# A change to a kernel

A Trainium2 kernel in raw Bass. Each change is traced through the code before it is run; then its result is given, and at the end why.

## The inputs

From the reference program:

~~~python
kernel_name = 'mk_prb_d1_jaxref_r8_8ea115'
_drawn_inputs = setup_inputs
def setup_inputs(seed: int=0):
    np.random.seed(seed)
    _w = jnp.asarray
    def _L0_attn_setup():
        import jax, jax.numpy as jnp
        import numpy as np
        N_EMBD = 128
        N_HEAD = 16
        HEAD_DIM = N_EMBD // N_HEAD
        LATENT_DIM = N_EMBD // 2
        B, T = (4, 256)
        key = jax.random.key(seed)
        ks = jax.random.split(key, 5)
        def init(k, fan_in, fan_out):
            bound = 1.0 / np.sqrt(fan_in)
            return jax.random.uniform(k, (fan_in, fan_out), jnp.float32, -bound, bound)
        return {'x': jax.random.normal(ks[0], (B, T, N_EMBD), jnp.float32), 'Wc_down': init(ks[1], N_EMBD, LATENT_DIM), 'Wq_up': init(ks[2], LATENT_DIM, N_EMBD), 'Wkv_up': init(ks[3], LATENT_DIM, 2 * HEAD_DIM), 'Wc_proj': init(ks[4], N_EMBD, N_EMBD)}
    _L0_attn_in = _L0_attn_setup()
    def _L0_ffn_setup():
        import jax, jax.numpy as jnp
        import numpy as np
        B, S, D, F, E, NS, K = (2, 128, 128, 512, 8, 8, 2)
        FS = F // NS
        key = jax.random.key(seed)
        ks = jax.random.split(key, 8)
        scale = 0.02
        return {'hidden_states': jax.random.normal(ks[0], (B, S, D), jnp.float32), 'gate_W': jax.random.normal(ks[1], (E, D), jnp.float32) * scale, 'w1_e': jax.random.normal(ks[2], (E, D, F), jnp.float32) * scale, 'w3_e': jax.random.normal(ks[3], (E, D, F), jnp.float32) * scale, 'w2_e': jax.random.normal(ks[4], (E, F, D), jnp.float32) * scale, 'w1_s': jax.random.normal(ks[5], (NS, D, FS), jnp.float32) * scale, 'w3_s': jax.random.normal(ks[6], (NS, D, FS), jnp.float32) * scale, 'w2_s': jax.random.normal(ks[7], (NS, FS, D), jnp.float32) * scale}
    _L0_ffn_in = _L0_ffn_setup()
    _d = {'L0_attn_x': _L0_attn_in['x'], 'L0_attn_Wc_down': _L0_attn_in['Wc_down'], 'L0_attn_Wq_up': _L0_attn_in['Wq_up'], 'L0_attn_Wkv_up': _L0_attn_in['Wkv_up'], 'L0_attn_Wc_proj': _L0_attn_in['Wc_proj'], 'L0_ffn_gate_W': _L0_ffn_in['gate_W'], 'L0_ffn_w1_e': _L0_ffn_in['w1_e'], 'L0_ffn_w3_e': _L0_ffn_in['w3_e'], 'L0_ffn_w2_e': _L0_ffn_in['w2_e'], 'L0_ffn_w1_s': _L0_ffn_in['w1_s'], 'L0_ffn_w3_s': _L0_ffn_in['w3_s'], 'L0_ffn_w2_s': _L0_ffn_in['w2_s']}
    _x0 = _d['L0_attn_x']
    _d['L0_attn_x'] = jax.random.normal(jax.random.fold_in(jax.random.key(seed), 1), (8, 512, 128), dtype=_x0.dtype)
    del _x0
    return _d
def setup_inputs(seed=0):
    import zlib
    import numpy as np
    out = dict(_drawn_inputs(seed))
    spreads = {}
    factors = {'L0_attn_Wc_down': 2.803,
     'L0_attn_Wq_up': 8.0,
     'L0_attn_Wkv_up': 2.872,
     'L0_attn_Wc_proj': 2.883,
     'L0_ffn_gate_W': 8.0,
     'L0_ffn_w1_e': 8.0,
     'L0_ffn_w3_e': 8.0,
     'L0_ffn_w2_e': 8.0,
     'L0_ffn_w1_s': 8.0,
     'L0_ffn_w3_s': 8.0,
     'L0_ffn_w2_s': 8.0}
    for name, (base, spread) in spreads.items():
        noise = np.random.default_rng([zlib.crc32(name.encode()), seed]).standard_normal(out[name].shape)
        drawn = base * np.exp(spread * noise) if base else spread * noise
        out[name] = jnp.asarray(drawn.astype(out[name].dtype))
    for name, factor in factors.items():
        out[name] = (out[name] * factor).astype(out[name].dtype)
    return out
~~~

## The kernel

This version passes the check below. Parts that the changes do not touch are left out, as marked.

~~~python
from contextlib import ExitStack
import concourse.bass as bass
from concourse import mybir
F32 = mybir.dt.float32
BF16 = mybir.dt.bfloat16
U32 = mybir.dt.uint32
I32 = mybir.dt.int32
ALU = mybir.AluOpType
ACT = mybir.ActivationFunctionType
AX = mybir.AxisListType
P = 128
D = 128
LAT = 64
HEADS, HD = 16, 8
GROUPS = 4
HG = HEADS // GROUPS
TB = 4
T = TB * P
B = 8
NT = B * TB
N = NT * P
EXPERTS, TOPK = 8, 2
F = 512
FC = F // P
EPS = 1e-5
SCALE = HD ** -0.5
NEVER = -3.0e38
ROUTED = 0.5 * 0.5
# ... lines 29 to 36 stand in the diff
STACKED = MROW + PARTS
PAYLOAD = 3 + PARTS
PCOL = {0: 0, 1: 512, 3: 896, 2: 1024}
PCOLS = 1280
A_BANKS = [(3, 0, 1), (3, 1, 1), (3, 2, 1), (3, 3, 1), (2, 0, 1), (2, 1, 1), (2, 2, 1), (2, 3, 1),
           (1, 0, 2), (1, 2, 2), (0, 0, 4)]
B_BANKS = [(h, 1, (0,)) for h in range(HG)] + [(h, 1, (1, 3)) for h in range(HG)] + [(0, 2, (2,)), (2, 2, (2,))]
NA, NB = len(A_BANKS), len(B_BANKS)
# ... lines 45 to 101 stand in the diff
    return 0 if isinstance(b, int) and b == 0 else each * b + (first - each)
def sequences(eng, run):
    run(0, FIRST)
    with eng.Fori(1, B - 1) as b:
        run(b, MID)
    run(B - 1, LAST)
def build(nc, x, Wc_down, Wq_up, Wkv_up, Wc_proj, gate_W, w1_e, w3_e, w2_e, w1_s, w3_s, w2_s, out):
# ... lines 109 to 118 stand in the diff
        def bank(name, shape):
            return ctx.enter_context(nc.psum_tensor(name, shape, F32))
        def sem(name):
            return ctx.enter_context(nc.semaphore(name))
        ring = bank("ring", [P, RING, 512])
        pvb = bank("pvb", [P, 512])
        gb = bank("gb", [P, 512])
# ... lines 126 to 136 stand in the diff
        wproj = sb("wproj", [P, D])
        gw = sb("gw", [EXPERTS, D])
        gwT = sb("gwT", [P, EXPERTS])
        ident = sb("ident", [P, P])
        ident16 = sb("ident16", [P, P], BF16)
        never = sb("never", [P, P], BF16)
        earlier = sb("earlier", [P, P], BF16)
        ones16 = sb("ones16", [P, P], BF16)
# ... lines 145 to 172 left out
        row_hot = sb("row_hot", [P, 2, TOPK, P], BF16)
        col_hot = sb("col_hot", [P, 2, TOPK, TILES], BF16)
        loaded = sb("loaded", [P, 2, TOPK, PAYLOAD, TILES], BF16)
        ids = sb("ids", [P, TILES], U32)
        gates = sb("gates", [P, TILES])
        experts_f = sb("experts_f", [1, TILES])
        experts = sb("experts", [1, TILES], I32)
        ids_now = sb("ids_now", [P, PER], U32)
        gates_now = sb("gates_now", [P, PER])
        latT = sb("latT", [P, T])
        qparts = sb("qparts", [P, PARTS, T], BF16)
        qleft = sb("qleft", [P, T])
        qst = sb("qst", [P, HEADS, T], BF16)
# ... lines 186 to 196 left out
        y = sb("y", [P, TB, D])
        yT = sb("yT", [P, T])
        xs = sb("xs", [P, 3, D])
        xsT = sb("xsT", [P, 2, P])
# ... lines 201 to 207 stand in the diff
        spare = probT[:].rearrange("p a h c -> p (a h c)")
        xn = spare[:, 0:N].rearrange("p (t d) -> p t d", d=D)
        NE = NT * EXPERTS
        room = [spare[:, N + NE * i:N + NE * (i + 1)] for i in range(14)]
        (lshift, lexp, probs, same, first, probs2, second, weight, cumul, rank, thresh, restart, picked,
         mask_room) = room
        mask16 = mask_room.bitcast(BF16)[:, 0:NE]
        grid = spare[0:1, N + 14 * NE:N + 14 * NE + TILES * EXPERTS]
        assert N + 14 * NE + TILES * EXPERTS <= 2 * HG * PCOLS
        q_dram = nc.dram_tensor("q_scratch", (PARTS, HEADS, HD, T), BF16, kind="Internal").ap()
# ... lines 218 to 220 left out
        s_w = [sem(f"weights_loaded_{e}") for e in range(1 + EXPERTS)]
        s_small = sem("small_weights_loaded")
        s_zero = sem("buffers_zeroed")
# ... lines 224 to 245 left out
        s_table = sem("table_ready")
        s_ids = sem("ids_ready")
        s_lat = sem("latent_ready")
        s_q1 = sem("query_first_part")
        s_q = sem("query_parts_ready")
        s_qst0 = sem("query_parts_stored")
        s_qst = sem("query_stack_loaded")
# ... lines 253 to 257 left out
        s_mT = sem("maxima_turned")
        s_mst = sem("maxima_stored")
        s_m = [sem(f"maxima_loaded_{g}") for g in range(GROUPS)]
        s_b = sem("b_scored")
        s_exp = sem("b_exped")
        s_pv = sem("heads_summed")
        s_hraw = sem("heads_saved")
        s_y = sem("heads_normed")
        s_yT = sem("yT_ready")
# ... lines 267 to 281 stand in the diff
        s_accs = sem("acc_saved")
        s_res = sem("result_ready")
        s_rl = [sem(f"routed_rows_loaded_{k}") for k in range(2)]
# ... lines 285 to 288 left out
        def misc_use(b, kind, item):
            return before(b, MISC_FIRST, MISC_MID) + misc_at[kind][item]
        def units(b):
# ... lines 292 to 299 stand in the diff
            x_tiles = x.rearrange("b (t p) d -> b p t d", p=P)
            out_tiles = out.rearrange("b (t p) d -> b p t d", p=P)
            for c in range(B):
                sp.dma_start(x_all[:, TB * c:TB * c + TB, :], x_tiles[c]).then_inc(s_xl[c], 16)
            sp.dma_start(gw[:], gate_W).then_inc(s_small, 16)
            sp.wait_ge(s_zero, 1)
# ... lines 306 to 309 left out
            for c in range(B):
                sp.wait_ge(s_norm, c + 1)
                rows = xn_dram[c * T:(c + 1) * T, :].rearrange("(t p) d -> p t d", p=P)
                sp.dma_start(rows, xn[:, TB * c:TB * c + TB, :]).then_inc(s_xnst, 16)
            sp.dma_start(xn_dram[N:N + P, :], zeros[:]).then_inc(s_xnst, 16)
            for e in range(EXPERTS):
                sp.dma_start(w1[:, 1 + e, :], w1_e[e]).then_inc(s_w[1 + e], 16)
                sp.dma_start(w3[:, 1 + e, :], w3_e[e]).then_inc(s_w[1 + e], 16)
                sp.dma_start(w2[:, 1 + e, :, :], w2_e[e].rearrange("(c p) d -> p c d", p=P)).then_inc(s_w[1 + e], 16)
# ... lines 319 to 341 stand in the diff
                        if c < B:
                            if c >= 2:
                                sp.wait_ge(s_merged, c - 1)
                            rows = r_dram[c * T:(c + 1) * T, :].rearrange("(t p) d -> p t d", p=P)
                            sp.dma_start(rbuf[:, c % 2, :].rearrange("p (t d) -> p t d", d=D), rows).then_inc(s_rl[c % 2], 16)
                        if 2 <= c < B + 1:
                            sp.wait_ge(s_merged, c - 1)
                            sp.dma_start(out_tiles[c - 2], x_all[:, TB * (c - 2):TB * (c - 1), :]).then_inc(s_out, 16)
                    sp.wait_ge(s_res, B)
                    sp.dma_start(out_tiles[B - 1], x_all[:, TB * (B - 1):TB * B, :]).then_inc(s_out, 16)
# ... lines 352 to 354 left out
        def _(pe):
            def transposes(of, eye, where, done):
                for t in range(TB):
                    last = nc.tensor.transpose(where(t), of(t), eye)
                last.then_inc(done, 1)
            def do(b, kind, item):
# ... lines 361 to 370 left out
                elif what == "keys":
                    for t in range(TB):
                        last = nc.tensor.matmul(misc[:, t * 2 * HD:(t + 1) * 2 * HD], latT[:, t * P:(t + 1) * P],
                                                wkv[:], start=(t == 0), stop=True, skip_group_check=True)
                    last.then_inc(s_misc, 1)
                elif what == "kstack":
# ... lines 377 to 384 stand in the diff
                    elif past[0] == "a":
                        pe.wait_ge(s_amax, A_ALL * b + NA * past[1] + past[2] + 1)
# ... lines 387 to 395 stand in the diff
                               lambda t: misc16[0:PARTS * HG, t * P:(t + 1) * P], s_misc)
                elif what == "pv":
                    pv(b, kind, item[1])
                elif what == "heads":
                    pe.wait_ge(s_hraw, GROUPS * b + item[1] + 1)
# ... lines 401 to 410 left out
                elif what == "g":
                    n = item[1]
                    pe_wait(s_gfree, units(b) + n)
                    if n < FC:
                        nc.tensor.matmul(gb[:], w1[:, 0, n * P:(n + 1) * P], xnT[:, bass.ds(b * T, T)], start=True,
# ... lines 416 to 426 stand in the diff
                    if n < FC:
                        nc.tensor.matmul(ub[:], w3[:, 0, n * P:(n + 1) * P], xnT[:, bass.ds(b * T, T)], start=True,
# ... lines 429 to 469 stand in the diff
                    if i == 0:
                        pe.wait_ge(s_spare, 1)
# ... lines 472 to 505 stand in the diff
                        w = T - s * P
                        nc.tensor.matmul(o[:, col:col + w], kst[0:STACKED, s * P:(s + 1) * P],
                                         qst[0:STACKED, HG * g + h, s * P:T], start=(col == 0), stop=False,
                                         skip_group_check=True)
                        col += w
                if len(key_tiles) * n == 1:
                    diagonal, eye = o[:, 0:P], ident16[:]
                else:
                    eye = ident16[:].unsqueeze(1).broadcast_to([P, 2, P])
                    diagonal = (o.rearrange("p (c w) -> p c w", w=P)[:, 0:4:3, :] if n == 1 else
                                o.rearrange("p (n c) -> p n c", n=2)[:, :, 0:P])
                nc.tensor.matmul(diagonal, never[:], eye, start=False, stop=True, skip_group_check=True).then_inc(s_b, 1)
            def pv(b, kind, g):
# ... lines 519 to 522 left out
                for s in range(TB):
                    for h in range(HG):
                        c = PCOL[s]
                        last = nc.tensor.matmul(pvb[32 * h:32 * h + 32, s * P:T], vaug[:, s, :],
# ... lines 527 to 532 left out
            def logits(c):
                pe.wait_ge(s_xnT, c + 1)
                for t in range(TB * c, TB * c + TB):
                    last = nc.tensor.matmul(pvb[:, t * EXPERTS:(t + 1) * EXPERTS], xnT[:, t * P:(t + 1) * P], gwT[:],
# ... lines 537 to 548 left out
            logits(B - 1)
            def sequence(b, kind):
                if kind == FIRST:
# ... lines 552 to 561 stand in the diff
            act.dma_start(w1[:, 0, :].rearrange("p (n f) -> p n f", n=8), w1_s.rearrange("n d f -> d n f")).then_inc(s_w[0], 16)
            act.dma_start(w3[:, 0, :].rearrange("p (n f) -> p n f", n=8), w3_s.rearrange("n d f -> d n f")).then_inc(s_w[0], 16)
            act.dma_start(w2[:, 0, :, :], w2_s.rearrange("n f d -> (n f) d").rearrange("(c p) d -> p c d", p=P)).then_inc(s_w[0], 16)
            for c in range(B):
                act.wait_ge(s_turn, c + 1)
                nc.scalar.copy(xnT[:, c * T:(c + 1) * T], (gb, ub)[c % 2][:]).then_inc(s_xnT, 1)
            def filled(b, kind, item):
                act.wait_ge(s_misc, misc_use(b, kind, item) + 1)
            def drained(s, n):
                act.wait_ge(s, n)
                act.sem_inc(s_free, 1)
            def do(b, kind, item):
# ... lines 574 to 590 left out
                elif what == "b":
# ... lines 592 to 594 left out
                    if i == 0:
                        if kind == FIRST and g == 0:
                            act.wait_ge(s_place, 1)
                            act.wait_ge(s_xnst, 16 * (B + 1))
                        if kind != FIRST or g >= 2:
                            act.wait_ge(s_pv, GROUPS * b + max(g - 1, 0))
# ... lines 601 to 607 stand in the diff
                    act.wait_ge(s_pv, GROUPS * b + g + 1)
                    if g:
                        act.wait_ge(s_misc, misc_use(b, kind, ("heads", g - 1)) + 1)
                    nc.scalar.copy(hraw[:], pvb[:]).then_inc(s_hraw, 1)
# ... lines 612 to 615 left out
                elif what == "out":
                    act.wait_ge(s_accfull, b + 1)
                    nc.scalar.copy(accs[:], acc[:]).then_inc(s_accs, 1)
                elif what == "g":
                    n = item[1]
                    act.wait_ge(s_g, units(b) + n + 1)
                    if kind != FIRST or n >= 2:
                        act.wait_ge(s_gfree, units(b) + max(n - 1, 0))
# ... lines 624 to 644 stand in the diff
            sequences(act, sequence)
        @block.vector
        def _(dve):
            count = {"local": 0, "base": 0}
            def link(ins):
                count["local"] += 1
                ins.then_inc(s_dve, 1)
                dve.wait_ge(s_dve, count["base"] + count["local"])
            def filled(b, kind, item):
                dve.wait_ge(s_misc, misc_use(b, kind, item) + 1)
# ... lines 655 to 662 left out
            def choose():
# ... lines 664 to 683 left out
                tt(by_expert(mask16).rearrange("p e t -> p t e"), by_token(first), by_token(second), ALU.add).then_inc(s_mask, 1)
            def place():
                numbers = count_f[:, 0:NT].unsqueeze(1).broadcast_to([P, EXPERTS, NT])
# ... lines 687 to 693 stand in the diff
                dve.sem_inc(s_spare, 1)
                link(tt(by_expert(same), spread(by_expert(cumul)[:, :, NT - 1], NT), by_expert(thresh), ALU.is_gt))
                link(nc.vector.tensor_reduce(tiles_of[:], by_expert(same), AX.X, ALU.add))
                link(nc.vector.tensor_tensor_scan(out=tile_end[:], data0=restart[:, 1:1 + EXPERTS], data1=tiles_of[:],
# ... lines 698 to 729 left out
            def slot(i):
# ... lines 731 to 734 left out
                for k in range(TOPK):
                    ins = nc.vector.tensor_scalar(col_hot[:, i % 2, k, :], count_f[:, 0:TILES], col_f[:, k, i:i + 1], None,
                                                  ALU.is_equal)
                link(ins)
                dve.sem_inc(s_hot, 1)
                tt(loaded[:, i % 2, 0], col_hot[:, i % 2, 0, :].unsqueeze(1).broadcast_to([P, PAYLOAD, TILES]),
# ... lines 741 to 749 stand in the diff
                link(nc.vector.tensor_scalar(col[:, 2], col[:, 2], pad_minus[:], pad_row[:], ALU.mult, ALU.add))
                link(tt(col[:, 0], col[:, 0], col[:, 2], ALU.add))
                link(nc.vector.tensor_copy(ids[:], col[:, 0]))
                link(tt(col[:, 3], col[:, 3], col[:, 4], ALU.add))
                link(tt(gates[:], col[:, 3], col[:, 5], ALU.add))
                dve.sem_inc(s_table, 1)
            def do(b, kind, item):
# ... lines 757 to 759 left out
                elif what == "place":
                    place()
                elif what == "slot":
                    slot(item[1])
                elif what == "table":
# ... lines 765 to 772 stand in the diff
                    dve.sem_inc(s_free, 1)
                    link(nc.vector.tensor_copy(qparts[:, 1, :], qleft[:]))
                    tt(qparts[:, 2, :], qleft[:], qparts[:, 1, :], ALU.subtract).then_inc(s_q, 1)
                elif what == "keys":
# ... lines 777 to 786 left out
                elif what == "a":
                    _, g, i = item
                    t, h0, n = A_BANKS[i]
# ... lines 790 to 805 stand in the diff
                    link(nc.vector.tensor_copy(mT[:], misc16[0:PARTS * HG, 0:T]))
                    dve.sem_inc(s_free, 1)
                    dve.sem_inc(s_mT, 1)
                elif what == "heads":
# ... lines 810 to 818 left out
                elif what == "u":
                    n = item[1]
                    if kind != FIRST or n:
                        dve.wait_ge(s_h, units(b) + n)
                    dve.wait_ge(s_th, units(b) + n + 1)
                    nc.vector.scalar_tensor_tensor(out=ga[:], in0=th[:, n % 2, :], scalar=1.0, in1=gb[:], op0=ALU.add,
                                                   op1=ALU.mult).then_inc(s_gfree, 1)
                elif what == "mul":
# ... lines 827 to 838 stand in the diff
                    dve.wait_ge(s_rl[c % 2], 16 * (c // 2 + 1))
                    rows = x_all[:, TB * c:TB * c + TB, :].rearrange("p t d -> p (t d)")
                    tt(rows, rows, rbuf[:, c % 2, :], ALU.add).then_inc(s_merged, 1)
                elif what == "out":
# ... lines 843 to 846 left out
                    tt(rows, rows, misc[:], ALU.add).then_inc(s_res, 1)
                    dve.wait_ge(s_res, b + 1)
                    dve.sem_inc(s_free, 1)
            def sequence(b, kind):
                count["base"] = before(b, links[FIRST], links[MID]) + links["ahead"]
                count["local"] = 0
# ... lines 853 to 859 stand in the diff
                for t in range(TB * c, TB * c + TB):
                    last = nc.vector.bn_stats(stats[:, t, :], x_all[:, t, :])
                link(last)
                for t in range(TB * c, TB * c + TB):
                    last = nc.vector.bn_aggr(meanvar[:, t, :], stats[:, t, :])
# ... lines 865 to 869 left out
            for c in range(B):
                dve.wait_ge(s_rstd, c // 4 + 1)
                for t in range(TB * c, TB * c + TB):
                    last = nc.vector.tensor_scalar(xn[:, t, :], x_all[:, t, :], meanvar[:, t, 0:1], rstd[:, t:t + 1],
# ... lines 874 to 883 left out
        def _(pool):
            for t in (wdown, wq, wkv, zeros):
                last = nc.gpsimd.memset(t[:], 0.0)
# ... lines 887 to 915 left out
            def do(b, kind, item):
                what = item[0]
                if what == "slot":
                    i = item[1]
                    pool.wait_ge(s_hot, i + 1)
                    nc.gpsimd.tensor_tensor(loaded[:, i % 2, 1], col_hot[:, i % 2, 1, :].unsqueeze(1).broadcast_to([P, PAYLOAD, TILES]),
                                            payload[:, 1, i, :].unsqueeze(2).broadcast_to([P, PAYLOAD, TILES]),
                                            ALU.mult).then_inc(s_madep, 1)
                elif what == "ids":
                    pool.wait_ge(s_ids, b)
                    pool.sem_inc(s_apart, 1)
                    for j in range(3):
# ... lines 928 to 940 stand in the diff
                    nc.gpsimd.indirect_dma_start(r_dram, bass.IndirectOffsetOnAxis(ids_now[:, j:j + 1], 0), ys[:, j % 3, :],
                                                 None, compute_op=ALU.add).then_inc(s_scat, 16)
            def sequence(b, kind):
                for item in items[kind]:
                    do(b, kind, item)
                if kind == FIRST:
                    pool.wait_ge(s_xnst, 16 * (B + 1))
# ... lines 948 to 965 left out
~~~

## The check

Each version is built for the chip and then run in the instruction-level simulator with its race detector on. The run must end, and the outputs must be finite and agree with the reference within bounds. A version can fail by a data race, a semaphore race, a deadlock, NaN or inf, wrong values, a read of memory that it has not written, or a refusal by the build. The simulator fills memory that was never written with NaN and refuses most reads of bytes that still belong to an earlier tile. The race detector takes semaphore waits and drains, with what follows from them, as order. Queue order serves between TensorE's matmuls and transposes, except in the row-tile case below; on another engine it does not order a compute instruction's write after an earlier compute instruction's read, whatever the distance. It also counts as data races, when nothing orders them, two engines on one PSUM bank and 32-partition quadrant, reads included; two matmuls from different row tiles of one tiling mode into one bank and quadrant; and two Pool instructions in which different Q7 cores both read or both write the same 16 partitions, the cores being counted from each operand's start partition. A wait on an engine's compute instruction covers its earlier compute instructions. Most reads of SBUF or PSUM bytes last written under another tensor's name are refused, padding included.

## Change 1, to the kernel above

~~~diff
--- before.py
+++ after.py
@@ -29,8 +29,9 @@
 SHARED = 0.5 * 0.5 / 8
 TILES = N * TOPK // P + EXPERTS
 MIDDLE = B - 2
-PER = TILES // MIDDLE
-assert PER * MIDDLE == TILES
+PER = 11
+REST = TILES - PER * MIDDLE
+assert 0 < REST <= PER
 PAD = N
 PARTS = 3
 MROW = 96
@@ -45,57 +46,63 @@
 RING = 2
 A_ALL, B_ALL = GROUPS * NA, GROUPS * NB
 FIRST, MID, LAST = "first", "middle", "last"
-UNITS = {FIRST: FC, MID: FC + PER, LAST: FC}
+SHARE = {FIRST: 0, MID: PER, LAST: REST}
+UNITS = {kind: FC + SHARE[kind] for kind in SHARE}
+PACE = {FIRST: dict(first=14, group=13, turn=14.5, b=20.5, pv=35, heads=37.5, early=3, end=96),
+        MID: dict(first=11, group=13, turn=14.5, b=20.5, pv=35, heads=37.5, early=4, end=92),
+        LAST: dict(first=11, group=11, turn=12.5, b=18.5, pv=31, heads=33.5, early=4, end=82)}
 def plan(kind):
+    pace = PACE[kind]
     at = []
     def put(time, *item):
         at.append((time, len(at), item))
-    put(0, "latent")
-    put(2, "query")
-    put(4, "keys")
-    put(9, "kstack")
+    put(0.5, "latent")
+    put(1.7, "query")
+    put(3, "keys")
+    put(6, "kstack")
     for g in range(GROUPS):
+        start = pace["first"] + pace["group"] * g
         for i in range(NA):
-            put(16 + NA * g + i, "a", g, i)
-        put(29 + NA * g, "maxima", g)
+            put(start + pace["group"] * i / NA, "a", g, i)
+        put(start + pace["group"] * (NA - 0.9) / NA, "split", g)
+        put(start + pace["turn"], "maxima", g)
         for i in range(NB):
-            put(37 + NA * g + i, "b", g, i)
-        put(51 + NA * g, "pv", g)
-        put(54 + NA * g, "heads", g)
-    put(92, "turn")
-    put(96 if kind == MID else 110.5, "project")
-    units = UNITS[kind]
-    span = 108 / units
+            put(start + pace["b"] + pace["group"] * i / NB, "b", g, i)
+        put(start + pace["pv"], "pv", g)
+        put(start + pace["heads"], "heads", g)
+    last = pace["first"] + pace["group"] * (GROUPS - 1) + pace["heads"]
+    put(last + 2, "turn")
+    put(max(last + 4, pace["end"] - 0.5), "project")
+    units, early = UNITS[kind], pace["early"]
+    def due(n):
+        return (pace["first"] * n / early if n <= early else
+                pace["first"] + (pace["end"] - pace["first"]) * (n - early) / (units - early))
     for n in range(units):
-        put(span * n, "g", n)
+        span = due(n + 1) - due(n)
+        put(due(n), "g", n)
         if n + 1 >= FC and n + 1 < units:
-            put(span * (n + 0.25), "xs", n + 1)
-        if n > FC:
-            put(span * (n + 0.25), "hturn", n - 1)
-        put(span * (n + 0.5), "u", n)
+            put(due(n) + 0.25 * span, "xs", n + 1)
+        put(due(n) + 0.5 * span, "u", n)
         if n:
-            put(span * (n + 0.75), "fin", n - 1)
-        put(span * (n + 0.8), "mul", n)
-    if units > FC:
-        put(109, "hturn", units - 1)
-    put(110, "fin", units - 1)
+            put(due(n) + 0.75 * span, "fin", n - 1)
+        put(due(n) + 0.8 * span, "mul", n)
+    put(due(units) - 0.6, "fin", units - 1)
     if kind == FIRST:
-        put(12, "choose")
-        put(13, "prefix")
-        put(14, "place")
+        put(11, "choose")
+        put(12, "prefix")
+        put(13, "place")
         for i in range(NT):
-            put(22 + 2.6 * i, "slot", i)
-        put(107, "table")
-    if kind == MID:
-        put(8, "ids")
+            put(16 + 2.3 * i, "slot", i)
+        put(92, "table")
+    else:
+        put(5, "ids")
     if kind == LAST:
         for c in range(B):
-            put(84 + 3 * c, "merge", c)
-    put(111, "out")
+            put(pace["end"] - 1 - B + c, "merge", c)
+    put(200, "out")
     return [item for _, _, item in sorted(at)]
 def uses_misc(item):
-    return item[0] in ("latent", "query", "keys", "kstack", "maxima", "heads", "turn", "xs", "out") or (
-        item[0] == "fin" and item[1] >= FC)
+    return item[0] in ("latent", "query", "keys", "kstack", "maxima", "heads", "turn", "out")
 def places(items, wanted):
     return {item: n for n, item in enumerate(i for i in items if wanted(i))}
 def before(b, first, each):
@@ -109,10 +116,9 @@
     items = {kind: plan(kind) for kind in (FIRST, MID, LAST)}
     misc_at = {kind: places(items[kind], uses_misc) for kind in items}
     MISC_FIRST, MISC_MID = len(misc_at[FIRST]), len(misc_at[MID])
-    ring_items = [i for i in items[MID] if i[0] in ("a", "b")]
-    ring_at = {item: n for n, item in enumerate(ring_items)}
-    assert len(ring_items) % RING == 0
-    assert all([i for i in items[kind] if i[0] in ("a", "b")] == ring_items for kind in items)
+    ring_items = {kind: [i for i in items[kind] if i[0] in ("a", "b")] for kind in items}
+    ring_at = {kind: {item: n for n, item in enumerate(ring_items[kind])} for kind in items}
+    assert (A_ALL + B_ALL) % RING == 0
     with ExitStack() as ctx:
         def sb(name, shape, dt=F32):
             return ctx.enter_context(nc.sbuf_tensor(name, shape, dt))
@@ -126,11 +132,13 @@
         ub = bank("ub", [P, 512])
         acc = bank("acc", [P, 512])
         misc = bank("misc", [P, 512])
-        turned = bank("turned", [P, 512])
+        slotb = bank("slotb", [P, 512])
         misc16 = misc[:].bitcast(BF16)
-        w1 = sb("w1", [P, 1 + EXPERTS, F])
-        w3 = sb("w3", [P, 1 + EXPERTS, F])
+        w13 = sb("w13", [P, 1 + EXPERTS, 2, F])
+        w1, w3 = w13[:, :, 0, :], w13[:, :, 1, :]
         w2 = sb("w2", [P, 1 + EXPERTS, FC, D])
+        w13_now = sb("w13_now", [P, 2, 2, F])
+        w2_now = sb("w2_now", [P, 2, FC, D])
         wdown = sb("wdown", [P, P])
         wq = sb("wq", [P, P])
         wkv = sb("wkv", [P, 2 * HD])
@@ -201,7 +209,6 @@
         th = sb("th", [P, 2, F])
         ga = sb("ga", [P, F])
         hid = sb("hid", [P, 2, F])
-        hT = sb("hT", [P, 2, F])
         ys = sb("ys", [P, 3, D])
         accs = sb("accs", [P, T])
         rbuf = sb("rbuf", [P, 2, TB * D])
@@ -267,15 +274,16 @@
         s_misc = sem("misc_filled")
         s_free = sem("misc_read")
         s_xs = [sem(f"slot_rows_gathered_{k}") for k in range(3)]
+        s_xt = sem("slot_rows_turning")
         s_xsT = sem("slot_rows_turned")
         s_g = sem("g_ready")
         s_th = sem("tanh_done")
         s_gfree = sem("g_read")
         s_u = sem("u_ready")
         s_h = sem("hidden_ready")
-        s_hread = sem("hidden_read")
-        s_ht = sem("hidden_turned")
-        s_hT = sem("turned_bank_read")
+        s_fin = sem("units_finished")
+        s_w13 = [sem(f"expert_in_weights_staged_{k}") for k in range(2)]
+        s_w2 = [sem(f"expert_out_weights_staged_{k}") for k in range(2)]
         s_ys = sem("slot_result_ready")
         s_scat = sem("routed_rows_added")
         s_accfull = sem("acc_ready")
@@ -292,8 +300,12 @@
             return before(b, UNITS[FIRST], UNITS[MID])
         def tiles(b):
             return PER * b - PER
-        def scores_out(item):
-            return ring[:, ring_at[item] % RING, :]
+        def staged(b, j):
+            return 16 * (((PER + 1 - j % 2) // 2) * (b - 1) + j // 2 + 1)
+        def gathered(b, j):
+            return 16 * (((PER + 2 - j % 3) // 3) * (b - 1) + j // 3 + 1)
+        def scores_out(kind, item):
+            return ring[:, ring_at[kind][item] % RING, :]
         block = ctx.enter_context(nc.Block())
         @block.sync
         def _(sp):
@@ -319,23 +331,56 @@
             def wait(s, n):
                 sp.wait_ge(s, n)
                 sp.sem_inc(s_apart, 1)
-            def sequence(b, kind):
-                wait(s_q, b + 1)
-                sp.dma_start(q_dram.rearrange("i h d t -> (h d) i t"), qparts[:]).then_inc(s_qst0, 16)
-                wait(s_qst0, 16 * (b + 1))
-                if kind != FIRST:
-                    wait(s_b, B_ALL * b)
-                else:
-                    wait(s_zero, 2)
-                for i in range(PARTS):
-                    for j in range(PARTS):
-                        row = (i * PARTS + j) * HD
-                        sp.dma_start(qst[row:row + HD, :, :], q_dram[i].rearrange("h d t -> d h t")).then_inc(s_qst, 16)
-                for g in range(GROUPS):
+            def stage_in(b, j):
+                wait(s_u, units(b) + (FC + j - 1 if j >= 2 else 0))
+                e = sp.value_load(experts[0:1, bass.ds(tiles(b) + j, 1)], min_val=0, max_val=EXPERTS - 1)
+                sp.dma_start(w13_now[:, j % 2], w13[:, e + 1]).then_inc(s_w13[j % 2], 16)
+                return e
+            def stage_out(b, j, e):
+                wait(s_fin, units(b) + (FC + j - 1 if j >= 2 else 0))
+                sp.dma_start(w2_now[:, j % 2], w2[:, e + 1]).then_inc(s_w2[j % 2], 16)
+            def do(b, kind, item):
+                what = item[0]
+                if what == "latent" and kind != FIRST:
+                    for j in range(2):
+                        expert[j] = stage_in(b, j)
+                elif what == "query":
+                    wait(s_q, b + 1)
+                    sp.dma_start(q_dram.rearrange("i h d t -> (h d) i t"), qparts[:]).then_inc(s_qst0, 16)
+                    wait(s_qst0, 16 * (b + 1))
+                    if kind != FIRST:
+                        wait(s_b, B_ALL * b)
+                    else:
+                        wait(s_zero, 2)
+                    for i in range(PARTS):
+                        for j in range(PARTS):
+                            row = (i * PARTS + j) * HD
+                            sp.dma_start(qst[row:row + HD, :, :], q_dram[i].rearrange("h d t -> d h t")).then_inc(s_qst, 16)
+                    if kind != FIRST:
+                        for j in range(2):
+                            stage_out(b, j, expert[j])
+                elif what == "u" and item[1] >= FC:
+                    j = item[1] - FC
+                    if j + 2 < SHARE[kind]:
+                        expert[j % 2] = stage_in(b, j + 2)
+                elif what == "fin" and item[1] >= FC:
+                    j = item[1] - FC
+                    if j + 2 < SHARE[kind]:
+                        stage_out(b, j + 2, expert[j % 2])
+                elif what == "maxima":
+                    g = item[1]
                     wait(s_mT, GROUPS * b + g + 1)
                     sp.dma_start(m_dram[g].rearrange("i h t -> (i h) t"), mT[:]).then_inc(s_mst, 16)
                     wait(s_mst, 16 * (GROUPS * b + g + 1))
                     sp.dma_start(qst[MROW:STACKED, HG * g:HG * g + HG, :], m_dram[g]).then_inc(s_m[g], 16)
+            expert = [None, None]
+            def sequence(b, kind):
+                for item in items[kind]:
+                    do(b, kind, item)
+                if kind == FIRST:
+                    for e in range(1, 1 + EXPERTS):
+                        sp.wait_ge(s_w[e], 48)
+                    sp.wait_ge(s_table, 1)
                 if kind == LAST:
                     sp.wait_ge(s_scat, 16 * (1 + TILES))
                     for c in range(B + 2):
@@ -377,8 +422,8 @@
                     pe.wait_ge(s_krows, b + 1)
                     transposes(lambda t: krows[:, t, :], ident16[:], lambda t: misc16[:, t * P:(t + 1) * P], s_misc)
                 elif what in ("a", "b"):
-                    k = ring_at[item]
-                    past = ring_items[k - RING]
+                    k = ring_at[kind][item]
+                    past = ring_items[kind][k - RING]
                     if k < RING:
                         if kind != FIRST:
                             pe.wait_ge(s_exp, B_ALL * b)
@@ -387,9 +432,9 @@
                     else:
                         pe.wait_ge(s_exp, B_ALL * b + NB * past[1] + past[2] + 1)
                     if what == "a":
-                        scores_a(b, item)
+                        scores_a(b, kind, item)
                     else:
-                        scores_b(b, item)
+                        scores_b(b, kind, item)
                 elif what == "maxima":
                     pe.wait_ge(s_mparts, GROUPS * b + item[1] + 1)
                     transposes(lambda t: mparts[:, t].rearrange("p i h -> p (i h)"), ident16[:],
@@ -416,11 +461,9 @@
                                          stop=True).then_inc(s_g, 1)
                     else:
                         j = n - FC
-                        expert[j % 2] = nc.tensor.value_load(experts[0:1, bass.ds(tiles(b) + j, 1)], min_val=0,
-                                                             max_val=EXPERTS - 1)
                         pe.wait_ge(s_xsT, tiles(b) + j + 1)
-                        nc.tensor.matmul(gb[:], xsT[:, j % 2, :], w1[:, expert[j % 2] + 1, :], start=True,
-                                         stop=True).then_inc(s_g, 1)
+                        pe.wait_ge(s_w13[j % 2], staged(b, j))
+                        expert_product(gb, 0, j, s_g)
                 elif what == "u":
                     n = item[1]
                     pe_wait(s_h, units(b) + n)
@@ -429,41 +472,36 @@
                                          stop=True).then_inc(s_u, 1)
                     else:
                         j = n - FC
-                        nc.tensor.matmul(ub[:], xsT[:, j % 2, :], w3[:, expert[j % 2] + 1, :], start=True,
-                                         stop=True).then_inc(s_u, 1)
+                        expert_product(ub, 1, j, s_u)
                 elif what == "xs":
                     j = item[1] - FC
-                    pe.wait_ge(s_xs[j % 3], 16 * ((PER // 3) * (b - 1) + j // 3 + 1))
-                    nc.tensor.transpose(misc[:, 0:P], xs[:, j % 3, :], ident[:]).then_inc(s_misc, 1)
-                elif what == "hturn":
-                    n = item[1]
-                    j = n - FC
-                    pe.wait_ge(s_h, units(b) + n + 1)
-                    pe.wait_ge(s_hT, tiles(b) + j + 1)
-                    for c in range(FC):
-                        last = nc.tensor.transpose(turned[:, c * P:(c + 1) * P], hid[:, n % 2, c * P:(c + 1) * P], ident[:])
-                    last.then_inc(s_ht, 1)
+                    pe.wait_ge(s_ys, tiles(b) + slot_uses(kind, item, "fin") + 1)
+                    pe.wait_ge(s_xs[j % 3], gathered(b, j))
+                    nc.tensor.transpose(slotb[:, 0:P], xs[:, j % 3, :], ident[:]).then_inc(s_xt, 1)
                 elif what == "fin":
                     n = item[1]
+                    pe.wait_ge(s_h, units(b) + n + 1)
                     if n < FC:
-                        pe.wait_ge(s_h, units(b) + n + 1)
                         if n == 0:
                             if kind != FIRST:
                                 pe.wait_ge(s_accs, b)
                         ins = nc.tensor.matmul(acc[:], w2[:, 0, n, :], hid[:, n % 2, :], start=(n == 0),
                                                stop=False, skip_group_check=True)
-                        ins.then_inc(s_hread, 1)
+                        ins.then_inc(s_fin, 1)
                     else:
                         j = n - FC
-                        pe.wait_ge(s_hT, tiles(b) + j + 2)
+                        pe.wait_ge(s_w2[j % 2], staged(b, j))
+                        pe.wait_ge(s_xsT, tiles(b) + slot_uses(kind, item, "xs"))
+                        if n < FC + 1 or slot_order(kind)[slot_order(kind).index(item) - 1][0] == "fin":
+                            pe.wait_ge(s_ys, tiles(b) + j + 1)
                         for c in range(FC):
-                            last = nc.tensor.matmul(misc[:, 0:D], hT[:, j % 2, c * P:(c + 1) * P],
-                                                    w2[:, expert[j % 2] + 1, c, :], start=(c == 0), stop=(c == FC - 1))
-                        last.then_inc(s_misc, 1)
+                            last = nc.tensor.matmul(slotb[:, 0:D], hid[:, n % 2, c * P:(c + 1) * P], w2_now[:, j % 2, c, :],
+                                                    start=(c == 0), stop=(c == FC - 1))
+                        last.then_inc(s_fin, 1)
                 elif what == "prefix":
                     pe.wait_ge(s_mask, 1)
-                    nc.tensor.matmul(turned[:, 0:NE], earlier[:], mask16, start=True, stop=True, skip_group_check=True)
-                    nc.tensor.matmul(turned[:, NE:2 * NE], ones16[:], mask16, start=False, stop=True,
+                    nc.tensor.matmul(slotb[:, 0:NE], earlier[:], mask16, start=True, stop=True, skip_group_check=True)
+                    nc.tensor.matmul(slotb[:, NE:2 * NE], ones16[:], mask16, start=False, stop=True,
                                      skip_group_check=True).then_inc(s_prefix, 1)
                 elif what == "slot":
                     i = item[1]
@@ -472,34 +510,43 @@
                     pe.wait_ge(s_made, i + 1)
                     pe.wait_ge(s_madep, i + 1)
                     for k in range(TOPK):
-                        ins = nc.tensor.matmul(turned[:, 0:PAYLOAD * TILES], row_hot[:, i % 2, k, :],
+                        ins = nc.tensor.matmul(slotb[:, 0:PAYLOAD * TILES], row_hot[:, i % 2, k, :],
                                                loaded[:, i % 2, k].rearrange("p c n -> p (c n)"),
                                                start=(i == 0 and k == 0), stop=(i == NT - 1 and k == TOPK - 1))
                     ins.then_inc(s_slot, 1)
-            expert = [None, None]
+            def expert_product(o, which, j, done):
+                for c in range(FC):
+                    last = nc.tensor.matmul(o[:, c * P:(c + 1) * P], w13_now[:, j % 2, which, c * P:(c + 1) * P],
+                                            xsT[:, j % 2, :], start=(c == 0), stop=True, skip_group_check=True)
+                last.then_inc(done, 1)
+            def slot_order(kind):
+                return [i for i in items[kind] if i[0] == "xs" or (i[0] == "fin" and i[1] >= FC)]
+            def slot_uses(kind, item, what):
+                order = slot_order(kind)
+                return sum(i[0] == what for i in order[:order.index(item)])
             def pe_wait(s, n):
                 if not (isinstance(n, int) and n == 0):
                     pe.wait_ge(s, n)
-            def scores_a(b, item):
+            def scores_a(b, kind, item):
                 _, g, i = item
                 t, h0, n = A_BANKS[i]
                 if (g, i) == (0, 0):
                     pe.wait_ge(s_qst, 16 * PARTS * PARTS * (b + 1))
                     pe.wait_ge(s_kst, b + 1)
                 keys = (t + 1) * P
-                o = scores_out(item)
+                o = scores_out(kind, item)
                 for h in range(n):
                     nc.tensor.matmul(o[:, h * keys:(h + 1) * keys], qst[0:MROW, HG * g + h0 + h, t * P:(t + 1) * P],
                                      kst[0:MROW, 0:keys], start=(h == 0), stop=False, skip_group_check=True)
                 diagonal = o[:, 0:n * keys].rearrange("p (h s) -> p h s", h=n)[:, :, t * P:keys]
                 nc.tensor.matmul(diagonal, ident16[:], never[:].unsqueeze(1).broadcast_to([P, n, P]), start=False,
                                  stop=True, skip_group_check=True).then_inc(s_a, 1)
-            def scores_b(b, item):
+            def scores_b(b, kind, item):
                 _, g, i = item
                 h0, n, key_tiles = B_BANKS[i]
                 if i == 0:
                     pe.wait_ge(s_m[g], 16 * (b + 1))
-                o = scores_out(item)
+                o = scores_out(kind, item)
                 col = 0
                 for h in range(h0, h0 + n):
                     for s in key_tiles:
@@ -552,10 +599,6 @@
                     pe.wait_ge(s_w[0], 48)
                 for item in items[kind]:
                     do(b, kind, item)
-                if kind == FIRST:
-                    for e in range(1, 1 + EXPERTS):
-                        pe.wait_ge(s_w[e], 48)
-                    pe.wait_ge(s_table, 1)
             sequences(pe, sequence)
         @block.scalar
         def _(act):
@@ -601,7 +644,7 @@
                     c = PCOL[key_tiles[0]]
                     w = sum(T - s * P for s in key_tiles)
                     nc.scalar.activation(probT[:, g % 2, h0:h0 + n, c:c + w],
-                                         scores_out(item).rearrange("p (h c) -> p h c", h=n), ACT.Exp,
+                                         scores_out(kind, item).rearrange("p (h c) -> p h c", h=n), ACT.Exp,
                                          scale=SCALE).then_inc(s_exp, 1)
                 elif what == "pv":
                     g = item[1]
@@ -624,21 +667,14 @@
                     nc.scalar.activation(th[:, n % 2, :], gb[:], ACT.Tanh, scale=0.5).then_inc(s_th, 1)
                 elif what == "xs":
                     j = item[1] - FC
-                    filled(b, kind, item)
-                    act.wait_ge(s_u, units(b) + item[1] - 1)
-                    nc.scalar.copy(xsT[:, j % 2, :], misc[:, 0:P]).then_inc(s_xsT, 1)
-                    drained(s_xsT, tiles(b) + j + 1)
-                elif what == "hturn":
-                    j = item[1] - FC
-                    act.wait_ge(s_ht, tiles(b) + j + 1)
-                    act.wait_ge(s_misc, misc_use(b, kind, ("fin", item[1] - 2)) + 1 if j >= 2 else misc_use(b, kind, ("xs", FC)) + 1)
-                    nc.scalar.copy(hT[:, j % 2, :], turned[:]).then_inc(s_hT, 1)
+                    act.wait_ge(s_xt, tiles(b) + j + 1)
+                    act.wait_ge(s_u, units(b) + (item[1] - 1 if j >= 2 else 0))
+                    nc.scalar.copy(xsT[:, j % 2, :], slotb[:, 0:P]).then_inc(s_xsT, 1)
                 elif what == "fin" and item[1] >= FC:
                     j = item[1] - FC
-                    filled(b, kind, item)
+                    act.wait_ge(s_fin, units(b) + item[1] + 1)
                     act.wait_ge(s_scat, 16 * (tiles(b) + 1 + max(j - 2, 0)))
-                    nc.scalar.copy(ys[:, j % 3, :], misc[:, 0:D]).then_inc(s_ys, 1)
-                    drained(s_ys, tiles(b) + j + 1)
+                    nc.scalar.activation(ys[:, j % 3, :], slotb[:, 0:D], ACT.Copy, scale=gates_now[:, j:j + 1]).then_inc(s_ys, 1)
             def sequence(b, kind):
                 for item in items[kind]:
                     do(b, kind, item)
@@ -687,7 +723,7 @@
                 link(nc.vector.tensor_scalar(by_expert(restart), numbers, 0.0, None, ALU.is_gt))
                 link(nc.vector.tensor_scalar(by_expert(thresh), numbers, float(P), None, ALU.mult))
                 dve.wait_ge(s_prefix, 1)
-                within, total = turned[:, 0:NE], turned[:, NE:2 * NE]
+                within, total = slotb[:, 0:NE], slotb[:, NE:2 * NE]
                 link(nc.vector.tensor_tensor_scan(out=cumul, data0=restart, data1=total, initial=0.0, op0=ALU.mult, op1=ALU.add))
                 link(tt(rank, cumul, total, ALU.subtract))
                 link(tt(rank, rank, within, ALU.add))
@@ -741,9 +777,9 @@
                    spread(payload[:, 0, i, :], TILES), ALU.mult).then_inc(s_made, 1)
             def table():
                 dve.wait_ge(s_slot, NT)
-                found = hT[:].rearrange("p a f -> p (a f)")[:, 0:PAYLOAD * TILES]
-                link(nc.vector.tensor_copy(found, turned[:, 0:PAYLOAD * TILES]))
-                dve.sem_inc(s_hT, 1)
+                found = rbuf[:].rearrange("p a f -> p (a f)")[:, 0:PAYLOAD * TILES]
+                link(nc.vector.tensor_copy(found, slotb[:, 0:PAYLOAD * TILES]))
+                dve.sem_inc(s_ys, 1)
                 col = found.rearrange("p (c n) -> p c n", c=PAYLOAD)
                 link(nc.vector.scalar_tensor_tensor(out=col[:, 0], in0=col[:, 1], scalar=float(P), in1=col[:, 0],
                                                     op0=ALU.mult, op1=ALU.add))
@@ -765,8 +801,9 @@
                     table()
                 elif what == "ids":
                     dve.wait_ge(s_scat, 16 * (tiles(b) + 1))
-                    nc.vector.tensor_copy(ids_now[:], ids[:, bass.ds(tiles(b), PER)])
-                    nc.vector.tensor_copy(gates_now[:], gates[:, bass.ds(tiles(b), PER)]).then_inc(s_ids, 1)
+                    n = SHARE[kind]
+                    nc.vector.tensor_copy(ids_now[:, 0:n], ids[:, bass.ds(tiles(b), n)])
+                    nc.vector.tensor_copy(gates_now[:, 0:n], gates[:, bass.ds(tiles(b), n)]).then_inc(s_ids, 1)
                 elif what == "query":
                     dve.wait_ge(s_q1, b + 1)
                     link(tt(qleft[:], misc[:], qparts[:, 0, :], ALU.subtract))
@@ -790,16 +827,20 @@
                     dve.wait_ge(s_a, A_ALL * b + NA * g + i + 1)
                     keys = (t + 1) * P
                     nc.vector.tensor_reduce(nmax[:, t, HG * g + h0:HG * g + h0 + n],
-                                            scores_out(item)[:, 0:n * keys].rearrange("p (h s) -> p h s", h=n), AX.X,
+                                            scores_out(kind, item)[:, 0:n * keys].rearrange("p (h s) -> p h s", h=n), AX.X,
                                             ALU.max, negate=True).then_inc(s_amax, 1)
-                elif what == "maxima":
+                elif what == "split":
                     g = item[1]
                     m = nmax[:, :, HG * g:HG * g + HG]
                     dve.wait_ge(s_amax, A_ALL * b + NA * (g + 1))
+                    if kind != FIRST or g:
+                        dve.wait_ge(s_mT, GROUPS * b + g)
                     link(nc.vector.tensor_copy(mparts[:, :, 0, :], m))
                     link(tt(mleft[:], m, mparts[:, :, 0, :], ALU.subtract))
                     link(nc.vector.tensor_copy(mparts[:, :, 1, :], mleft[:]))
                     tt(mparts[:, :, 2, :], mleft[:], mparts[:, :, 1, :], ALU.subtract).then_inc(s_mparts, 1)
+                elif what == "maxima":
+                    g = item[1]
                     filled(b, kind, item)
                     if kind != FIRST or g:
                         dve.wait_ge(s_mst, 16 * (GROUPS * b + g))
@@ -827,12 +868,10 @@
                     n = item[1]
                     dve.wait_ge(s_u, units(b) + n + 1)
                     dve.wait_ge(s_gfree, units(b) + n + 1)
-                    if 2 <= n < FC + 2:
-                        dve.wait_ge(s_hread, FC * b + n - 1)
-                    elif n >= 2:
-                        dve.wait_ge(s_ht, tiles(b) + n - FC - 1)
-                    gate = SHARED if n < FC else gates_now[:, n - FC:n - FC + 1]
-                    nc.vector.scalar_tensor_tensor(out=hid[:, n % 2, :], in0=ga[:], scalar=gate, in1=ub[:], op0=ALU.mult,
+                    if kind != FIRST or n >= 2:
+                        dve.wait_ge(s_fin, units(b) + max(n - 1, 0))
+                    scale = SHARED if n < FC else 1.0
+                    nc.vector.scalar_tensor_tensor(out=hid[:, n % 2, :], in0=ga[:], scalar=scale, in1=ub[:], op0=ALU.mult,
                                                    op1=ALU.mult).then_inc(s_h, 1)
                 elif what == "merge":
                     c = item[1]
@@ -853,7 +892,7 @@
                 for item in items[kind]:
                     do(b, kind, item)
                 assert count["local"] == links[kind], (kind, count["local"])
-            each = {"choose": 17, "place": 29, "slot": 1, "table": 7, "query": 2, "keys": 4, "maxima": 4, "heads": 2}
+            each = {"choose": 17, "place": 29, "slot": 1, "table": 7, "query": 2, "keys": 4, "split": 3, "maxima": 1, "heads": 2}
             links = {kind: sum(each.get(i[0], 0) for i in items[kind]) for kind in items}
             for c in range(B):
                 dve.wait_ge(s_xl[c], 16)
@@ -928,13 +967,13 @@
                         gather(b, j)
                 elif what == "xs":
                     j = item[1] - FC
-                    if j + 3 < PER:
+                    if j + 3 < SHARE[kind]:
                         pool.wait_ge(s_xsT, tiles(b) + j + 1)
                         pool.sem_inc(s_apart, 1)
                         gather(b, j + 3)
                 elif what == "fin" and item[1] >= FC:
                     j = item[1] - FC
-                    pool.wait_ge(s_ys, tiles(b) + j + 1)
+                    pool.wait_ge(s_ys, tiles(b) + j + 2)
                     pool.sem_inc(s_apart, 1)
                     pool.wait_ge(s_scat, 16 * (tiles(b) + j + 1))
                     pool.sem_inc(s_apart, 1)
~~~

### Trace

1. Hunks, in order.
 - Constants: `PER = 11`, `REST`, `SHARE`, `UNITS`, `PACE`. `plan()` is retimed, gains "split", drops "hturn", gives LAST routed units, and moves "merge". `uses_misc` loses xs and fin.
 - `ring_at` and `ring_items` become per kind.
 - Memory: bank `turned` becomes `slotb`; `w1`/`w3` become views of `w13`; new `w13_now`, `w2_now`; `hT` is removed.
 - Semaphores: new `s_xt`, `s_fin`, `s_w13[2]`, `s_w2[2]`; `s_hread`, `s_ht`, `s_hT` go. New helpers `staged`, `gathered`.
 - SP walks the plan and stages expert weights. PE computes expert products already transposed. ACT applies the gate. DVE splits "maxima" in two, and the table goes to `rbuf`. Pool uses `SHARE` and the shifted `s_ys` count.

2. Constants. N = 32·128 = 4096, so TILES = 8192/128 + 8 = 72. MIDDLE = 6, PER = 11, REST = 72 − 66 = 6. UNITS are FIRST 4, MID 15, LAST 10. `tiles(b)` = 11b − 11, so b = 7 gives 66, and `ids[:, bass.ds(66, 6)]` ends exactly at 72. In bounds.

3. Do the staging counts match the DMAs? In a MID block, even j (0..10) are 6 and odd are 5; `(PER + 1 - j % 2) // 2` gives 6 and 5. The gathers for j%3 = 0, 1, 2 are 4, 4, 3; `(PER + 2 - j % 3) // 3` gives 13//3 = 4, 12//3 = 4, 11//3 = 3. Both agree.

4. Can `w13_now` be overwritten while it is read? `stage_in(b, j)` for j ≥ 2 waits on `s_u` at units(b)+FC+j−1, which is the u of unit FC+j−2, the last reader of that half. For j < 2 it waits for all units of the earlier blocks. `stage_out` does the same with `s_fin`. PE reads behind `s_w13` at `staged(b, j)` and `s_w2` likewise, so two DMAs on one semaphore never overlap. The expert-weight waits moved to SP (`sp.wait_ge(s_w[e], 48)`, `sp.wait_ge(s_table, 1)`), and SP is now the reader of the routed slices `w13[:, e + 1]` and `w2[:, e + 1]` and of `experts`. Closed.

5. Is the expert arithmetic right? `expert_product` puts w1 chunk c as stationary and `xsT` as moving, giving [f, token] at columns c·128. `hid` is then F-chunk by token, and fin uses it as stationary with `w2_now[:, j % 2, c, :]`, giving [token, D]. The gate is per token, which is now the partition of `ys`, so `scale=gates_now[:, j:j + 1]` is the right per-partition operand. The Trainium skill's ScalarE page allows a `[128,1]` pointer scale. ACT sees `gates_now` through `s_ids`, the Pool gather, `s_xs`, PE and `s_fin`. The rewrite waits for all scatters of the previous block, each of which follows that block's ACT reads. Closed.

6. Is `slotb` safe with two uses? In MID the order on it is xs4, xs5, xs6, fin4, xs7, fin5, …, xs14, fin12, fin13, fin14. xs5 follows g4, which waits for `s_xsT` of slot 0. fin4 waits for `s_xsT` at tiles+3 (xs4, xs5, xs6 copied). xs7 waits for `s_ys` at tiles+1+1, so fin4's output has been read. fin13 follows a fin and waits at tiles+9+1, which is the table plus fins 0..8. The +1 is `dve.sem_inc(s_ys, 1)` in `table()`, and Pool's `tiles(b) + j + 2` matches. Closed.

7. Does the split of "maxima" keep its order? In MID the last a of a group comes at start+11.82, the split at start+11.94, and maxima at start+14.5, before the next split at start+24.94. The split waits on `s_mT` at 4b+g, so the PE read of the earlier `mparts` is over. Links are 3 in split and 1 in maxima, as `each` says. The ring has 84 items per block, an even number, so the slots keep their parity across blocks. `hid` and `th` rewrites wait on `s_fin` and `s_gfree` at units+n−1, or on all earlier units when n is 0. Closed.

8. `rbuf` as the table's scratch: 6·72 = 432 of 1024 elements, all written before they are read. SP's later DMA into it comes after SP's wait on `s_table`. Closed. The growth in SBUF is 8 + 4 − 4 = 8 KiB less small items; allocations are left out, so a total cannot be formed.

9. The LAST block now has routed units. Where do the merges stand against them? PACE[LAST] has first = 11, early = 4, end = 82. due(4) = 11, and each later unit takes 71/6 = 11.83. Unit 9 (the last, j = 5): due(9) = 70.17, u at 76.08, mul at 79.63, fin at 82 − 0.6 = 81.4. The merges are at `pace["end"] - 1 - B + c` = 73 + c, that is 73 to 80. So on DVE merge 0 (73) to merge 3 (76) come before u 9, and merges 4 to 6 also come before mul 9.

10. What does merge 0 wait for? DVE: `dve.wait_ge(s_rl[c % 2], 16 * (c // 2 + 1))`, so `s_rl[0]` ≥ 16. That semaphore is raised only by SP's load of `r_dram` rows into `rbuf`, which stands after `sp.wait_ge(s_scat, 16 * (1 + TILES))` = 16·73 = 1168.

11. Can `s_scat` reach 1168 without unit 9? Its baseline is 16·1, as `dve.wait_ge(s_scat, 16 * (tiles(b) + 1))` shows, where tiles(1) = 0. Each routed fin adds 16. MID gives 6·11 = 66 and LAST gives 6, so 73 increments of 16 are exactly all of them. Without the scatter of slot 71 the count stops at 16·72 = 1152 at most.

12. What does the scatter of slot 71 need? Pool's fin 9 waits for `s_ys` at 66+5+2, which is ACT's copy after `s_fin` of unit 9. PE's fin 9 has `pe.wait_ge(s_h, units(b) + n + 1)`, and that increment is the DVE mul of unit 9 at place 79.63. DVE issues its list in order and stands at merge 0, at 73. The cycle is DVE merge 0 → `s_rl[0]` → SP → `s_scat` 1168 → Pool → ACT → PE fin 9 → `s_h` → DVE mul 9, behind merge 0. No other engine raises `s_rl` or `s_h`. In the code before the change LAST had UNITS equal to FC, so every scatter belonged to an earlier block and merges in mid-plan could finish; now they cannot.

13. Could the loop part stop earlier? SP at its "u" and "fin" items waits for the PE item at the same place in the plan, and those need only earlier places. The "latent" staging waits for units of the previous block. No cycle appears in FIRST or MID.

14. Weighing: staging, bank reuse, gating and counts all close, with an unformed SBUF total as a small doubt about the build. The cycle in block 7 holds on every schedule, because it rests on DVE program order and exact semaphore totals. The forecast is that blocks 0 to 6 run, and block 7 stops with DVE at merge 0, SP waiting on `s_scat`, and PE starved behind them.

Verdict before the run: it deadlocks (chance of passing: 3 in 100).

### Result

The version deadlocked.

~~~text
DeadlockException: Deadlock detected!
simulate(): machine quiescent with 10 timeline(s) still parked — deadlock:
  Core 0: ACT waits for PE, PE waits for ACT.
  The program has branches, so an instruction said to be still to come may never run.
  Core 0: ACT is stuck at I-4003 (TensorCopy, kernel.py:657): misc_filled (Sem164) is 110 and must be >= 111. PE I-3258 (Matmult, kernel.py:403) would add 1, but comes 4 instructions after I-3254, where PE is stuck; 1 more instruction would add to it.
  Core 0: PE is stuck at I-3254 (EventSemaphore, just before kernel.py:403): misc_read (Sem165) is 109 and must be >= 110. ACT I-4005 (EventSemaphore, just before kernel.py:677) would add 1, but comes 1 instruction after I-4003, where ACT is stuck; 2 more instructions would add to it.
  Core 0: DVE is stuck at I-5571 (TensorTensor, kernel.py:698): routed_rows_loaded_0 (Sem186) is 0 and must be >= 16. SP I-849 (DMACopy, kernel.py:391) would add 16, but SP is stuck at it; 3 more instructions would add to it.
  Core 0: PL is stuck at I-5946 (EventSemaphore, just before kernel.py:980): slot_result_ready (Sem181) is 72 and must be >= 73. ACT I-4008 (Activation, ker
~~~

## Trying a fix

Step 12's cycle: DVE waits at `routed_rows_loaded_0` (0 of 16), and Pool needs `slot_result_ready` 73 = 66+5+2, slot 71's result. Merge places 73 to 80 also hold back heads 3, hence `misc_read` 109 of 110. A repair that moves only the merges must place every merge after DVE's mul 9 and heads 3, but before "out".

~~~diff
--- before.py
+++ after.py
@@ -99,5 +99,5 @@
     if kind == LAST:
         for c in range(B):
-            put(pace["end"] - 1 - B + c, "merge", c)
+            put(pace["end"] + c, "merge", c)
     put(200, "out")
     return [item for _, _, item in sorted(at)]
~~~

The merges now stand at 82 to 89, behind heads 3 at 77.5, mul 9 at 79.63, fin 9 at 81.4 and "project" at 81.5, and before "out" at 200. Slot 71 can therefore be scattered before DVE waits for rows. Counts, links and memory stay unchanged, and merge 7 still precedes the last residual addition. The remaining risk is a race or wrong values in the final merges and output, which the deadlock hid; left-out lines there cannot be checked. Chance of passing: 85 in 100.

The patched version passed the check.

The run confirms that with merges at 82 to 89 block 7 ends and the outputs agree; nothing ran on a chip. The patch cures the fault. It gives up the merges' places among the last routed unit's items, an overlap that the wait on all scatters never allowed. That heads 3 is the missing read of `misc` is a guess at left-out lines, though the try states it flatly. No other printed place needs mending.

## Why change 1 failed

The deciding rule comes from the code: DVE issues its items in plan order, so a wait may not ask for a total that an item still behind it on DVE has to complete. Before the change "merge" followed routed work of earlier blocks, none of it behind it on DVE. A chip would hang too, since the Trainium skill's hang page lists unsatisfiable semaphore waits.

The trace in hindsight. The forecast was right, and steps 9 to 12 decided it; they hold. Step 12's chain through `s_h` is a real cycle in the code, but PE was stopped sooner, through `misc`, at "turn" (79.5), the 13th of the 14 uses in block 7. The trace missed that second path, which likely runs through heads 3 behind the same merge. The result agrees with the forecast that blocks 0 to 6 finish. The patched version settles step 8's open space doubt, as it leaves the allocations alone, and it supports steps 3 to 7 for the simulator.

To carry over. When work is moved within a plan or into another block of it, check every in-order engine for a wait on a total that the moved work completes, and place that wait after the last item of the same engine that the total needs, directly or through other engines.
